# Bounding the number of indirect DMAs in flight on the Pool queue, in the row sort and in the output scatter

A Trainium2 kernel in raw Bass, reviewed for correctness before it was run.

## The reference

~~~python
import numpy as np
import jax
import jax.numpy as jnp
def _softmax(x, axis=-1):
    return jax.nn.softmax(x, axis=axis)
def _gelu(x):
    return jax.nn.gelu(x, approximate=True)
def _silu(x):
    return jax.nn.silu(x)
def _sigmoid(x):
    return jax.nn.sigmoid(x)
def _layernorm(x, axis=-1, eps=1e-05):
    m = jnp.mean(x, axis=axis, keepdims=True)
    v = jnp.var(x, axis=axis, keepdims=True)
    return (x - m) / jnp.sqrt(v + eps)
def _scatter_add(tgt, idx, src, axis=0):
    return tgt.at[idx].add(src)
def _segment_sum(src, seg, n):
    return jax.ops.segment_sum(src, seg, n)
kernel_name = 'mk_macaron_d1_jaxref_r8_4f13b4'
def setup_inputs(seed: int=0):
    np.random.seed(seed)
    _w = jnp.asarray
    def _L0_attn_setup():
        import jax, jax.numpy as jnp
        import numpy as np
        E = 128
        H = 16
        D = E // H
        B = 2
        N = 1024
        CHUNK = 128
        LAYER_IDX = 0
        NUM_LAYERS = 12
        EPS = 1e-05
        def _build_slopes(n):
            def po2(m):
                start = 2.0 ** (-2.0 ** (-(np.log2(m) - 3)))
                return [start * start ** i for i in range(m)]
            if np.log2(n).is_integer():
                return po2(n)
            closest = 2 ** int(np.floor(np.log2(n)))
            return po2(closest) + _build_slopes(2 * closest)[0::2][:n - closest]
        def _slope_rate():
            s = np.array(_build_slopes(H), dtype=np.float32)
            s = s * (1.0 - LAYER_IDX / (NUM_LAYERS - 1) + 1e-05)
            return jnp.asarray(s)
        def lightning_attn(q, k, v, s):
            b, h, n, d = q.shape
            nc = n // CHUNK
            idx = jnp.arange(CHUNK, dtype=q.dtype)
            diff = idx[:, None] - idx[None, :]
            mask = jnp.where(diff >= 0, jnp.exp(-s[:, None, None] * diff), 0.0)
            lam_q = jnp.exp(-s[:, None] * (idx + 1.0))
            lam_k = jnp.exp(-s[:, None] * (CHUNK - 1.0 - idx))
            lam_c = jnp.exp(-s * CHUNK)
            def to_chunks(t):
                return t.reshape(b, h, nc, CHUNK, d).transpose(2, 0, 1, 3, 4)
            qc, kc, vc = (to_chunks(q), to_chunks(k), to_chunks(v))
            def step(kv, xs):
                qi, ki, vi = xs
                scores = jnp.einsum('bhid,bhjd->bhij', qi, ki) * mask
                o = jnp.einsum('bhij,bhjd->bhid', scores, vi)
                o = o + lam_q[:, :, None] * jnp.einsum('bhid,bhde->bhie', qi, kv)
                kv = lam_c[:, None, None] * kv + jnp.einsum('bhid,bhie->bhde', ki * lam_k[:, :, None], vi)
                return (kv, o)
            kv0 = jnp.zeros((b, h, d, d), q.dtype)
            _, o = jax.lax.scan(step, kv0, (qc, kc, vc))
            return o.transpose(1, 2, 0, 3, 4).reshape(b, h, n, d)
        key = jax.random.key(seed)
        ks = jax.random.split(key, 8)
        sc = 1.0 / np.sqrt(E)
        return {'x': jax.random.normal(ks[0], (B, N, E), jnp.float32), 'Wq': jax.random.normal(ks[1], (E, E), jnp.float32) * sc, 'Wk': jax.random.normal(ks[2], (E, E), jnp.float32) * sc, 'Wv': jax.random.normal(ks[3], (E, E), jnp.float32) * sc, 'Wo': jax.random.normal(ks[4], (E, E), jnp.float32) * sc, 'gamma': jnp.ones((E,), jnp.float32), 'beta': jnp.zeros((E,), jnp.float32), 'Wg1': jax.random.normal(ks[5], (E, D), jnp.float32) * sc, 'Wg2': jax.random.normal(ks[6], (D, E), jnp.float32) * (1.0 / np.sqrt(D))}
    _L0_attn_in = _L0_attn_setup()
    def _L0_ffn_setup():
        import jax, jax.numpy as jnp
        import numpy as np
        D_MODEL, D_FF, N_EXP = (128, 512, 8)
        key = jax.random.key(seed)
        ks = jax.random.split(key, 8)
        s = lambda fan_in: 1.0 / np.sqrt(fan_in)
        x = jax.random.normal(ks[0], (4, 256, D_MODEL), dtype=jnp.float32)
        Wr = jax.random.uniform(ks[1], (N_EXP, D_MODEL), jnp.float32, -s(D_MODEL), s(D_MODEL))
        br = jax.random.uniform(ks[2], (N_EXP,), jnp.float32, -s(D_MODEL), s(D_MODEL))
        W1 = jax.random.uniform(ks[3], (N_EXP, D_FF, D_MODEL), jnp.float32, -s(D_MODEL), s(D_MODEL))
        b1 = jax.random.uniform(ks[4], (N_EXP, D_FF), jnp.float32, -s(D_MODEL), s(D_MODEL))
        W2 = jax.random.uniform(ks[5], (N_EXP, D_MODEL, D_FF), jnp.float32, -s(D_FF), s(D_FF))
        b2 = jax.random.uniform(ks[6], (N_EXP, D_MODEL), jnp.float32, -s(D_FF), s(D_FF))
        return {'x': x, 'Wr': Wr, 'br': br, 'W1': W1, 'b1': b1, 'W2': W2, 'b2': b2}
    _L0_ffn_in = _L0_ffn_setup()
    _d = {'L0_attn_x': _L0_attn_in['x'], 'L0_attn_Wq': _L0_attn_in['Wq'], 'L0_attn_Wk': _L0_attn_in['Wk'], 'L0_attn_Wv': _L0_attn_in['Wv'], 'L0_attn_Wo': _L0_attn_in['Wo'], 'L0_attn_gamma': _L0_attn_in['gamma'], 'L0_attn_beta': _L0_attn_in['beta'], 'L0_attn_Wg1': _L0_attn_in['Wg1'], 'L0_attn_Wg2': _L0_attn_in['Wg2'], 'L0_ffn_Wr': _L0_ffn_in['Wr'], 'L0_ffn_br': _L0_ffn_in['br'], 'L0_ffn_W1': _L0_ffn_in['W1'], 'L0_ffn_b1': _L0_ffn_in['b1'], 'L0_ffn_W2': _L0_ffn_in['W2'], 'L0_ffn_b2': _L0_ffn_in['b2']}
    _x0 = _d['L0_attn_x']
    _d['L0_attn_x'] = jax.random.normal(jax.random.fold_in(jax.random.key(seed), 1), (4, 1024, 128), dtype=_x0.dtype)
    del _x0
    return _d
def reference(L0_attn_x, L0_attn_Wq, L0_attn_Wk, L0_attn_Wv, L0_attn_Wo, L0_attn_gamma, L0_attn_beta, L0_attn_Wg1, L0_attn_Wg2, L0_ffn_Wr, L0_ffn_br, L0_ffn_W1, L0_ffn_b1, L0_ffn_W2, L0_ffn_b2):
    def _L0_attn_ref(x, Wq, Wk, Wv, Wo, gamma, beta, Wg1, Wg2):
        import jax, jax.numpy as jnp
        import numpy as np
        E = 128
        H = 16
        D = E // H
        B = 2
        N = 1024
        CHUNK = 128
        LAYER_IDX = 0
        NUM_LAYERS = 12
        EPS = 1e-05
        def _build_slopes(n):
            def po2(m):
                start = 2.0 ** (-2.0 ** (-(np.log2(m) - 3)))
                return [start * start ** i for i in range(m)]
            if np.log2(n).is_integer():
                return po2(n)
            closest = 2 ** int(np.floor(np.log2(n)))
            return po2(closest) + _build_slopes(2 * closest)[0::2][:n - closest]
        def _slope_rate():
            s = np.array(_build_slopes(H), dtype=np.float32)
            s = s * (1.0 - LAYER_IDX / (NUM_LAYERS - 1) + 1e-05)
            return jnp.asarray(s)
        def lightning_attn(q, k, v, s):
            b, h, n, d = q.shape
            nc = n // CHUNK
            idx = jnp.arange(CHUNK, dtype=q.dtype)
            diff = idx[:, None] - idx[None, :]
            mask = jnp.where(diff >= 0, jnp.exp(-s[:, None, None] * diff), 0.0)
            lam_q = jnp.exp(-s[:, None] * (idx + 1.0))
            lam_k = jnp.exp(-s[:, None] * (CHUNK - 1.0 - idx))
            lam_c = jnp.exp(-s * CHUNK)
            def to_chunks(t):
                return t.reshape(b, h, nc, CHUNK, d).transpose(2, 0, 1, 3, 4)
            qc, kc, vc = (to_chunks(q), to_chunks(k), to_chunks(v))
            def step(kv, xs):
                qi, ki, vi = xs
                scores = jnp.einsum('bhid,bhjd->bhij', qi, ki) * mask
                o = jnp.einsum('bhij,bhjd->bhid', scores, vi)
                o = o + lam_q[:, :, None] * jnp.einsum('bhid,bhde->bhie', qi, kv)
                kv = lam_c[:, None, None] * kv + jnp.einsum('bhid,bhie->bhde', ki * lam_k[:, :, None], vi)
                return (kv, o)
            kv0 = jnp.zeros((b, h, d, d), q.dtype)
            _, o = jax.lax.scan(step, kv0, (qc, kc, vc))
            return o.transpose(1, 2, 0, 3, 4).reshape(b, h, n, d)
        b, n, e = x.shape
        s = _slope_rate()
        silu = jax.nn.silu
        q = silu(x @ Wq)
        k = silu(x @ Wk)
        v = silu(x @ Wv)
        split = lambda t: t.reshape(b, n, H, D).transpose(0, 2, 1, 3)
        o = lightning_attn(split(q), split(k), split(v), s)
        o = o.transpose(0, 2, 1, 3).reshape(b, n, e)
        mu = jnp.mean(o, axis=-1, keepdims=True)
        var = jnp.var(o, axis=-1, keepdims=True)
        o = (o - mu) * jax.lax.rsqrt(var + EPS) * gamma + beta
        gate = jax.nn.sigmoid(x @ Wg1 @ Wg2)
        return o * gate @ Wo
    def _L0_ffn_ref(x, Wr, br, W1, b1, W2, b2):
        import jax, jax.numpy as jnp
        import numpy as np
        D_MODEL, D_FF, N_EXP = (128, 512, 8)
        B, S, D = x.shape
        xf = x.reshape(-1, D)
        logits = xf @ Wr.T + br
        expert_idx = jnp.argmax(logits, axis=-1)
        h = jax.nn.relu(jnp.einsum('td,efd->etf', xf, W1) + b1[:, None, :])
        y = jnp.einsum('etf,edf->etd', h, W2) + b2[:, None, :]
        out = y[expert_idx, jnp.arange(xf.shape[0])]
        return out.reshape(B, S, D)
    x = L0_attn_x
    x = x + 0.5 * _L0_ffn_ref(_layernorm(x, axis=-1), L0_ffn_Wr, L0_ffn_br, L0_ffn_W1, L0_ffn_b1, L0_ffn_W2, L0_ffn_b2)
    x = x + _L0_attn_ref(_layernorm(x, axis=-1), L0_attn_Wq, L0_attn_Wk, L0_attn_Wv, L0_attn_Wo, L0_attn_gamma, L0_attn_beta, L0_attn_Wg1, L0_attn_Wg2)
    x = x + 0.5 * _L0_ffn_ref(_layernorm(x, axis=-1), L0_ffn_Wr, L0_ffn_br, L0_ffn_W1, L0_ffn_b1, L0_ffn_W2, L0_ffn_b2)
    return x
_drawn_inputs = setup_inputs
def setup_inputs(seed=0):
    import zlib
    import numpy as np
    out = dict(_drawn_inputs(seed))
    spreads = {'L0_attn_gamma': (1.0, 0.2), 'L0_attn_beta': (0.0, 0.1)}
    factors = {'L0_ffn_b1': 2.772}
    for name, (base, spread) in spreads.items():
        noise = np.random.default_rng([zlib.crc32(name.encode()), seed]).standard_normal(out[name].shape)
        drawn = base * np.exp(spread * noise) if base else spread * noise
        out[name] = jnp.asarray(drawn.astype(out[name].dtype))
    for name, factor in factors.items():
        out[name] = (out[name] * factor).astype(out[name].dtype)
    return out
~~~

## The kernel before

This version passed the check below.

Parts that the change does not touch are left out, as marked.

~~~python
from collections import namedtuple
from contextlib import ExitStack
import numpy as np
import concourse.bass as bass
from concourse import mybir
F32 = mybir.dt.float32
BF16 = mybir.dt.bfloat16
I32 = mybir.dt.int32
ALU = mybir.AluOpType
ACT = mybir.ActivationFunctionType
AX_X = mybir.AxisListType.X
P = 128
BATCH, SEQ, D = 4, 1024, 128
STEPS = SEQ // P
TOKEN_TILES = BATCH * STEPS
EXPERTS, FF = 8, 512
FB = FF // P
GROUPS = 2
GROUP_STEPS = STEPS // GROUPS
GROUP_TILES = TOKEN_TILES // GROUPS
SLOT_TILES = GROUP_TILES + EXPERTS - 1
LAYER_TILES = GROUPS * SLOT_TILES
LAYERS = 2
UNITS = LAYERS * GROUPS
NO_TOKEN = BATCH * SEQ
HEADS = 16
HD = D // HEADS
PAIRS = HEADS // 2
UH = HD * HD
UW = HEADS * UH
EPS = 1e-5
ROW = 272
ID_AT = 2 * D
RING = 24
W1_BUFS = 4
LOAD_SEMS = 8
SCATTER_SEMS = 12
ROUND = 1.5 * 2.0 ** 23
RSQRT_MAGIC = float(0x5F3759DF + 0x00800000)
ROOT_3_8 = float(np.sqrt(3 / 8))
CONST = {}
_at = 0
for _name, _width in (("ident", P), ("carry_mask", P), ("decay_q", P), ("decay_k", P), ("decay_c", 1),
                      ("upper", P), ("ones", P), ("not_first", EXPERTS * GROUP_TILES),
                      ("prefer", EXPERTS), ("slot_tile", SLOT_TILES), ("token", TOKEN_TILES)):
    CONST[_name] = (_at, _width)
    _at += _width
CONST_W = _at
Step = namedtuple("Step", "n par")
BIAS_W = FF + D
def step(k):
    return Step(k, k % 2)
def wait(eng, sem, value):
    if value > 0:
        eng.wait_ge(sem, value)
class Chain:
    def __init__(self, eng, sem):
        self.eng, self.sem, self.k = eng, sem, 0
    def link(self, ins):
        self.k += 1
        ins.then_inc(self.sem, 1)
        self.eng.wait_ge(self.sem, self.k)
def build(nc, x, w1t, bias, w2t, wrt, br, wqkv, wg1t, wg2, wo, gamma, beta, decay, const, out):
    with ExitStack() as ctx:
        def sb(name, shape, dt=F32):
            return ctx.enter_context(nc.sbuf_tensor(name, shape, dt))
        def pb(name, shape=(P, 512)):
            return ctx.enter_context(nc.psum_tensor(name, list(shape), F32))
        def sem(name):
            return ctx.enter_context(nc.semaphore(name))
        slots_in = [nc.dram_tensor(f"slots_in{u}", (SLOT_TILES * P, ROW), F32, kind="Internal").ap() for u in range(UNITS)]
        x1 = nc.dram_tensor("x1", (BATCH * SEQ, D), F32, kind="Internal").ap()
        rows = sb("rows", [P, TOKEN_TILES * ROW])
        ring = sb("ring", [P, RING * ROW])
        w1_ring = [sb(f"w1_ring{i}", [P, FF]) for i in range(W1_BUFS)]
        w2_sb = sb("w2_sb", [P, EXPERTS * FF])
        b1_rows = sb("b1_rows", [EXPERTS, FF])
        b1_t = sb("b1_t", [P, EXPERTS * FB])
        b2_sb = sb("b2_sb", [P, EXPERTS * D])
        b1_cur = [sb(f"b1_cur{i}", [P, FB]) for i in range(2)]
        slot_xT = [sb(f"slot_xT{i}", [P, P]) for i in range(2)]
        hT_a, hT_b = ([sb(f"hT_{h}{i}", [P, 2 * P]) for i in range(2)] for h in "ab")
        fill = sb("fill", [P, ROW])
        decay_sb = sb("decay_sb", [P, HEADS * P])
        const_sb = sb("const_sb", [P, CONST_W])
        wr_sb = sb("wr_sb", [P, EXPERTS])
        br_sb = sb("br_sb", [P, EXPERTS])
        wqkv_sb = sb("wqkv_sb", [P, 3 * D])
        wo_sb = sb("wo_sb", [P, D])
        wg_sb = sb("wg_sb", [P, D])
        gb_sb = sb("gb_sb", [P, 2])
        upper_bf = sb("upper_bf", [P, P], BF16)
        ones_bf = sb("ones_bf", [P, P], BF16)
        xn = sb("xn", [P, BATCH * D])
        xnT = [sb(f"xnT{i}", [P, BATCH * P]) for i in range(2)]
        rnT = [sb(f"rnT{i}", [P, BATCH * P]) for i in range(2)]
        qkv = [sb(f"qkv{i}", [P, BATCH * 3 * D]) for i in range(2)]
        gateT = [sb(f"gateT{i}", [P, BATCH * P]) for i in range(2)]
        outer_all = sb("outer_all", [P, 2 * BATCH * UW])
        outer = [outer_all[:, i * BATCH * UW:(i + 1) * BATCH * UW] for i in range(2)]
        kd = [sb(f"kd{i}", [P, BATCH * D]) for i in range(2)]
        qdT = [sb(f"qdT{i}", [P, BATCH * P]) for i in range(2)]
        qS = [sb(f"qS{i}", [P, 512]) for i in range(3)]
        o_in = sb("o_in", [P, BATCH * D])
        o_all = sb("o_all", [P, BATCH * D])
        o_n = sb("o_n", [P, BATCH * D])
        o_nT = sb("o_nT", [P, BATCH * P])
        o_gT = sb("o_gT", [P, BATCH * P])
        wg1_sb, wg2_sb = o_gT[0:HD, 0:D], o_gT[0:HD, D:2 * D]
        carry = sb("carry", [P, BATCH * D])
        carry_new = sb("carry_new", [P, BATCH * D])
        logits = sb("logits", [P, TOKEN_TILES * EXPERTS])
        onehot_bf = sb("onehot_bf", [P, GROUP_TILES * EXPERTS], BF16)
        total = sb("total", [P, GROUP_TILES * EXPERTS])
        upto = sb("upto", [P, GROUP_TILES * EXPERTS])
        place = sb("place", [P, GROUP_TILES * EXPERTS])
        pick = place
        best = sb("best", [P, GROUP_TILES])
        tiles_e = sb("tiles_e", [P, EXPERTS])
        ends_e = sb("ends_e", [P, EXPERTS])
        base_e = sb("base_e", [P, EXPERTS])
        ended = logits[0:1, 0:SLOT_TILES * EXPERTS]
        slot_of_f = sb("slot_of_f", [P, GROUP_TILES])
        owner_f = sb("owner_f", [1, SLOT_TILES])
        owner_ff = sb("owner_ff", [1, LAYER_TILES], I32)
        owner_d = sb("owner_d", [1, LAYER_TILES], I32)
        owner_fb = sb("owner_fb", [1, LAYER_TILES], I32)
        slot_of = [sb(f"slot_of{u}", [P, GROUP_TILES], I32) for u in range(UNITS)]
        AHEAD, OUTPUT, ROUTED = 0, BATCH, 2 * BATCH
        LN_W = max(3 * BATCH, GROUP_TILES)
        st = sb("st", [P, LN_W, 6])
        mean2, var, yy, tt, uu = (sb(n, [P, LN_W]) for n in ("mean2", "var", "yy", "tt", "uu"))
        rstd = [sb(f"rstd{i}", [P, LN_W]) for i in range(2)]
        shift = [sb(f"shift{i}", [P, LN_W]) for i in range(2)]
        bank = [pb(f"bank{i}") for i in range(8)]
        def cst(name, rows_=P):
            a, w = CONST[name]
            return const_sb[0:rows_, a:a + w]
        ident = cst("ident")
        onehot = cst("upper")
        per_batch = lambda ap, w=D: ap.rearrange("p (b d) -> p b d", b=BATCH)
        rows_v = rows[:, :].rearrange("p (t w) -> p t w", w=ROW)
        row_of = lambda t: rows[:, t * ROW:(t + 1) * ROW]
        x_of = lambda t: rows[:, t * ROW:t * ROW + D]
        n_of = lambda t: rows[:, t * ROW + D:t * ROW + 2 * D]
        x_of_step = lambda s: rows_v[:, s * BATCH:(s + 1) * BATCH, 0:D]
        in_ring = lambda G, lo=0, hi=ROW: ring[:, G % RING * ROW + lo:G % RING * ROW + hi]
        ids_in_ring = lambda G: in_ring(G, ID_AT, ID_AT + 1).bitcast(I32)
        x_loaded = [sem(f"x_loaded{c}") for c in range(STEPS)]
        const_loaded, decay_loaded = sem("const_loaded"), sem("decay_loaded")
        router_loaded, attn_w_loaded = sem("router_loaded"), sem("attn_w_loaded")
        w2_loaded, b1_loaded, b2_loaded = sem("w2_loaded"), sem("b1_loaded"), sem("b2_loaded")
        fill_ready, ids_ready = sem("fill_ready"), sem("ids_ready")
        slots_filled = [sem(f"slots_filled{u}") for u in range(UNITS)]
        bf_ready, wg_ready, wg_copied = sem("bf_ready"), sem("wg_ready"), sem("wg_copied")
        by_unit = lambda name: [sem(f"{name}{u}") for u in range(UNITS)]
        rnT_ready, rnT_copied, rows_kept = sem("rnT_ready"), sem("rnT_copied"), sem("rows_kept")
        logits_ready, logits_added = sem("logits_ready"), sem("logits_added")
        logits_added0 = [sem(f"logits_added0_{g}") for g in range(GROUPS)]
        ln_chain0 = [sem(f"ln_chain0_{g}") for g in range(GROUPS)]
        route_chain, onehot_ready, counts_ready, counts_read, slots_known, owners_known = (
            by_unit("route_chain"), by_unit("onehot_ready"), by_unit("counts_ready"), by_unit("counts_read"),
            by_unit("slots_known"), by_unit("owners_known"))
        rows_sorted = by_unit("rows_sorted")
        slot_loaded = [sem(f"slot_loaded{r}") for r in range(LOAD_SEMS)]
        scattered = [sem(f"scattered{r}") for r in range(SCATTER_SEMS)]
        w1_loaded = [sem(f"w1_loaded{r}") for r in range(W1_BUFS)]
        xT_ready, xT_copied, b1_copied = sem("xT_ready"), sem("xT_copied"), sem("b1_copied")
        up_a, up_b, relu_a, relu_b = sem("up_a"), sem("up_b"), sem("relu_a"), sem("relu_b")
        down_done, biased, y_done = sem("down_done"), sem("biased"), sem("y_done")
        ln_chain, ln_ready, xn_done, xnT_ready, xnT_copied = (
            sem("ln_chain"), sem("ln_ready"), sem("xn_done"), sem("xnT_ready"), sem("xnT_copied"))
        qkv_ready, qkv_done, gate_ready, gate_done = sem("qkv_ready"), sem("qkv_done"), sem("gate_ready"), sem("gate_done")
        outer_done, kd_done, qT_ready, qdT_done = sem("outer_done"), sem("kd_done"), sem("qT_ready"), sem("qdT_done")
        state_ready, qS_done, o_in_done = sem("state_ready"), sem("qS_done"), sem("o_in_done")
        inter_ready, o_done, delta_ready, delta_copied, carry_done = (
            sem("inter_ready"), sem("o_done"), sem("delta_ready"), sem("delta_copied"), sem("carry_done"))
        on_done, onT_ready, onT_copied, gated, wo_ready, res_done = (
            sem("on_done"), sem("onT_ready"), sem("onT_copied"), sem("gated"),
            sem("wo_ready"), sem("res_done"))
        b2_halved, carry_aged = sem("b2_halved"), sem("carry_aged")
        delta_masked = sem("delta_masked")
        first_outer_done, table_loaded = sem("first_outer_done"), sem("table_loaded")
        WARM0, WARM1 = 3, 4
        TURNS = range(-1, STEPS)
        ln_turn = lambda k: max(k + 1, 0)
        EARLY_SCATTERS = 6
        ROUTE_TURN = GROUP_STEPS - 1 + 3
        xT_bank, bank_a, bank_b, y_bank = bank[0], bank[1], bank[2], bank[6]
        counts_bank = bank[5]
        router_bank = [bank[4], bank[7]]
        SMALL = 11
        wait_scattered = lambda eng, G: eng.wait_ge(scattered[G % SCATTER_SEMS], 16 * (G // SCATTER_SEMS + 1))
        layer_of = lambda G: G // LAYER_TILES
        unit_of = lambda G: G // SLOT_TILES
        first_of_unit = lambda G: G % SLOT_TILES == 0
        def outer_product(eng, n, half, b):
            w = HEADS // 2
            at = b * 3 * D + half * w * HD
            k_ = qkv[n % 2][:, at + D:at + D + w * HD].unsqueeze(2).to_broadcast([P, w * HD, HD])
            v_ = (qkv[n % 2][:, at + 2 * D:at + 2 * D + w * HD].rearrange("p (h e) -> p h e", e=HD)
                  .unsqueeze(2).to_broadcast([P, w, HD, HD]))
            u_ = outer[n % 2][:, b * UW + half * w * UH:b * UW + (half + 1) * w * UH]
            return eng.tensor_tensor(u_.rearrange("p (h d e) -> p h d e", d=HD, e=HD),
                                     k_.rearrange("p (h d) e -> p h d e", d=HD), v_, ALU.mult)
        block = ctx.enter_context(nc.Block())
        @block.sync
        def _(sp):
            by_step = lambda ap: ap.rearrange("(b c p) d -> p c b d", b=BATCH, p=P)
            x_v, x1_v = by_step(x), by_step(x1)
            for c in range(STEPS):
                sp.dma_start(x_of_step(c), x_v[:, c]).then_inc(x_loaded[c], 16)
            def fill_slots(u):
                sp.dma_start(slots_in[u].rearrange("(p t) w -> p t w", p=P),
                             fill[:, :].unsqueeze(1).to_broadcast([P, SLOT_TILES, ROW])).then_inc(slots_filled[u], 16)
            sp.wait_ge(fill_ready, 3)
            fill_slots(0)
            fill_slots(1)
            def load_slot(G):
                u = unit_of(G)
                if first_of_unit(G):
                    sp.wait_ge(rows_sorted[u], 16 * GROUP_TILES)
                if G >= RING:
                    wait_scattered(sp, G - RING)
                at = (G - u * SLOT_TILES) * P
                sp.dma_start(in_ring(G), slots_in[u][at:at + P, :]).then_inc(slot_loaded[G % LOAD_SEMS], 16)
            def load_w1(G):
                if first_of_unit(G):
                    sp.wait_ge(owners_known[unit_of(G)], 1)
                k = G % LAYER_TILES
                e = sp.value_load(owner_ff[0:1, k:k + 1], min_val=0, max_val=(EXPERTS - 1) * FF)
                wait(sp, up_b, G - W1_BUFS + 1)
                sp.dma_start(w1_ring[G % W1_BUFS][:, :], w1t[:, bass.ds(e, FF)]).then_inc(w1_loaded[G % W1_BUFS], 16)
            def load_x1(c):
                sp.dma_start(x_of_step(c), x1_v[:, c]).then_inc(x_loaded[c], 16)
            SLOTS_AHEAD, W1_AHEAD, X1_AT = 6, 3, 32
            def loads(first, end, hooks):
                for G in range(first - SLOTS_AHEAD, end):
                    if G in hooks:
                        hooks[G]()
                    if G + SLOTS_AHEAD < end:
                        load_slot(G + SLOTS_AHEAD)
                    if first <= G + W1_AHEAD < end:
                        load_w1(G + W1_AHEAD)
            def first_group_back():
                for G in range(SLOT_TILES):
                    wait_scattered(sp, G)
                for c in range(GROUP_STEPS):
                    load_x1(c)
            loads(0, LAYER_TILES, {X1_AT: first_group_back})
            for G in range(SLOT_TILES, LAYER_TILES):
                wait_scattered(sp, G)
            for c in range(GROUP_STEPS, STEPS):
                load_x1(c)
            fill_slots(2)
            fill_slots(3)
            loads(LAYER_TILES, LAYERS * LAYER_TILES, {})
            for G in range(LAYERS * LAYER_TILES - SCATTER_SEMS, LAYERS * LAYER_TILES):
                wait_scattered(sp, G)
        @block.gpsimd
        def _(pool):
            pool.memset(fill[:, 0:ID_AT], 0.0).then_inc(fill_ready, 1)
            pool.memset(fill[:, ID_AT + 1:ROW], 0.0).then_inc(fill_ready, 1)
            pool.memset(fill[:, ID_AT:ID_AT + 1].bitcast(I32), NO_TOKEN).then_inc(fill_ready, 1)
            pool.memset(rows_v[:, :, ID_AT + 1:ROW], 0.0).then_inc(ids_ready, 1)
            pool.memset(carry[:, :], 0.0).then_inc(carry_done, 1)
            def sort_rows(u):
                pool.wait_ge(rows_kept, (u + 1) * GROUP_STEPS)
                pool.wait_ge(ids_ready, 2)
                pool.wait_ge(slots_known[u], 1)
                pool.wait_ge(slots_filled[u], 16)
                for t in range(GROUP_TILES):
                    pool.indirect_dma_start(
                        slots_in[u], bass.IndirectOffsetOnAxis(ap=slot_of[u][:, t:t + 1], axis=0),
                        row_of(u % GROUPS * GROUP_TILES + t), None).then_inc(rows_sorted[u], 16)
            def scatter(first, end):
                for G in range(first, end):
                    pool.wait_ge(y_done, G + 1)
                    if G >= SCATTER_SEMS:
                        wait_scattered(pool, G - SCATTER_SEMS)
                    pool.indirect_dma_start(
                        x1 if layer_of(G) == 0 else out, bass.IndirectOffsetOnAxis(ap=ids_in_ring(G), axis=0),
                        in_ring(G, 0, D), None, bounds_check=NO_TOKEN - 1,
                        oob_is_err=False).then_inc(scattered[G % SCATTER_SEMS], 16)
            def decay_keys(n):
                pool.wait_ge(qkv_done, BATCH * (n + 1))
                wait(pool, delta_ready, n - 1)
                pool.tensor_tensor(per_batch(kd[n % 2][:, :]),
                                   qkv[n % 2][:, :].rearrange("p (b w) -> p b w", b=BATCH)[:, :, D:2 * D],
                                   cst("decay_k").unsqueeze(1).to_broadcast([P, BATCH, D]), ALU.mult).then_inc(kd_done, 1)
            def update_carry(n):
                pool.wait_ge(delta_copied, n + 1)
                pool.tensor_tensor(per_batch(carry_new[:, :]), per_batch(carry_new[:, :]),
                                   cst("carry_mask").unsqueeze(1).to_broadcast([P, BATCH, D]),
                                   ALU.mult).then_inc(delta_masked, 1)
                pool.wait_ge(delta_masked, n + 1)
                pool.wait_ge(carry_aged, n + 1)
                pool.tensor_tensor(carry[:, :], carry[:, :], carry_new[:, :], ALU.add).then_inc(carry_done, 1)
            def outer_products(n):
                pool.wait_ge(qkv_done, BATCH * (n + 1))
                wait(pool, state_ready, PAIRS * (n - 1))
                for h in range(2):
                    if n > 0 or h > 0:
                        for b in range(BATCH):
                            last = outer_product(pool, n, h, b)
                        last.then_inc(outer_done, 1)
            sort_rows(0)
            sort_rows(1)
            scatter(0, LAYER_TILES)
            for n in range(STEPS):
                outer_products(n)
                if n + 1 < STEPS:
                    decay_keys(n)
                if n > 0:
                    update_carry(n - 1)
            sort_rows(2)
            scatter(LAYER_TILES, LAYER_TILES + EARLY_SCATTERS)
            sort_rows(3)
            scatter(LAYER_TILES + EARLY_SCATTERS, LAYERS * LAYER_TILES)
        @block.scalar
        def _(act):
            act.dma_start(const_sb[:, :], const).then_inc(const_loaded, 16)
            act.dma_start(wr_sb[:, :], wrt).then_inc(router_loaded, 16)
            act.dma_start(br_sb[:, :], br.partition_broadcast(P)).then_inc(router_loaded, 16)
            act.wait_ge(const_loaded, 16)
            nc.scalar.activation(gateT[0][:, 0:1], cst("decay_c"), ACT.Silu).then_inc(table_loaded, 1)
            act.wait_ge(x_loaded[GROUP_STEPS - 1], 16)
            by_expert_in = bias.rearrange("(e w) -> e w", w=BIAS_W)
            act.dma_start(b1_rows[:, :], by_expert_in[:, 0:FF]).then_inc(b1_loaded, 16)
            for dst, src in ((wqkv_sb[:, :], wqkv), (wo_sb[:, :], wo), (wg1_sb, wg1t), (wg2_sb, wg2)):
                act.dma_start(dst, src).then_inc(attn_w_loaded, 16)
            act.dma_start(gb_sb[:, 0:1], gamma).then_inc(attn_w_loaded, 16)
            act.dma_start(gb_sb[:, 1:2], beta).then_inc(attn_w_loaded, 16)
            act.dma_start(b2_sb[:, :].rearrange("p (e d) -> p e d", d=D),
                          by_expert_in[:, FF:BIAS_W].partition_broadcast(P)).then_inc(b2_loaded, 16)
            act.dma_start(w2_sb[:, :], w2t).then_inc(w2_loaded, 16)
            act.dma_start(decay_sb[:, :], decay).then_inc(decay_loaded, 16)
            def normalise(dst, src, par, col, done):
                for b in range(BATCH):
                    nc.scalar.activation(dst[:, b * D:(b + 1) * D], src(b), ACT.Identity,
                                         bias=shift[par][:, col + b:col + b + 1],
                                         scale=rstd[par][:, col + b:col + b + 1]).then_inc(done, 1)
            def route_copy(r, par, src):
                act.wait_ge(rnT_ready, r + 1)
                wait(act, logits_ready, r - 1)
                nc.scalar.activation(rnT[par][:, :], src[:, :], ACT.Copy).then_inc(rnT_copied, 1)
            def expert_pass(l, between):
                base, end = l * LAYER_TILES, (l + 1) * LAYER_TILES
                def copy_xT(G):
                    act.wait_ge(xT_ready, G + 1)
                    wait(act, up_b, G - 1)
                    nc.scalar.activation(slot_xT[G % 2][:, :], xT_bank[:, 0:P], ACT.Copy).then_inc(xT_copied, 1)
                def copy_b1(G):
                    if first_of_unit(G):
                        act.wait_ge(owners_known[unit_of(G)], 1)
                    e = act.value_load(owner_fb[0:1, G - base:G - base + 1], min_val=0, max_val=(EXPERTS - 1) * FB)
                    wait(act, relu_b, G - 1)
                    wait(act, relu_a, G - 1)
                    nc.scalar.activation(b1_cur[G % 2][:, :], b1_t[:, bass.ds(e, FB)], ACT.Copy).then_inc(b1_copied, 1)
                def relu_first(G):
                    act.wait_ge(up_a, G + 1)
                    act.wait_ge(b1_copied, G + 1)
                    wait(act, down_done, G - 1)
                    for f in range(2):
                        last = nc.scalar.activation(hT_a[G % 2][:, f * P:(f + 1) * P], bank_a[:, f * P:(f + 1) * P], ACT.Relu,
                                                    bias=b1_cur[G % 2][:, f:f + 1])
                    last.then_inc(relu_a, 1)
                for G in range(base - 1, end):
                    if G - base in between:
                        between[G - base]()
                    if G + 1 < end:
                        copy_b1(G + 1)
                        copy_xT(G + 1)
                    if G >= base:
                        relu_first(G)
            def attn_front(s):
                act.wait_ge(xnT_ready, s.n + 1)
                wait(act, gate_ready, s.n - 1)
                nc.scalar.activation(xnT[s.par][:, :], bank[5][:, :], ACT.Copy).then_inc(xnT_copied, 1)
                if s.n >= 2:
                    age_carry(s.n - 2)
                wait(act, qS_done, PAIRS * (s.n - 1))
                wait(act, outer_done, 2 * (s.n - 1) - 1)
                if s.n == 2:
                    act.wait_ge(first_outer_done, 1)
                wait(act, kd_done, s.n - 1)
                wait(act, delta_ready, s.n - 1)
                for b in range(BATCH):
                    act.wait_ge(qkv_ready, BATCH * s.n + b + 1)
                    nc.scalar.activation(qkv[s.par][:, b * 3 * D:(b + 1) * 3 * D], bank[3 + b % 2][:, 0:3 * D],
                                         ACT.Silu).then_inc(qkv_done, 1)
            def gate_tanh(s):
                act.wait_ge(gate_ready, s.n + 1)
                wait(act, gated, s.n - 1)
                nc.scalar.activation(gateT[s.par][:, :], bank[6][:, :], ACT.Tanh, scale=0.5).then_inc(gate_done, 1)
            def normalise_output(k):
                act.wait_ge(ln_ready, ln_turn(k) + 1)
                wait(act, onT_ready, k - 1)
                normalise(o_n, lambda b: o_all[:, b * D:(b + 1) * D], k % 2, OUTPUT, on_done)
            def output_copy(k):
                act.wait_ge(onT_ready, k)
                wait(act, gated, k - 1)
                nc.scalar.activation(o_nT[:, :], bank[3][:, :], ACT.Identity, bias=gb_sb[:, 1:2],
                                     scale=gb_sb[:, 0:1]).then_inc(onT_copied, 1)
            def normalise_routed(k):
                act.wait_ge(ln_ready, ln_turn(k) + 1)
                for b in range(BATCH):
                    t, col = (k - 2) * BATCH + b, ROUTED + b
                    last = nc.scalar.activation(n_of(t), x_of(t), ACT.Identity,
                                                bias=shift[k % 2][:, col:col + 1], scale=rstd[k % 2][:, col:col + 1])
                last.then_inc(rows_kept, 1)
            def age_carry(k):
                act.wait_ge(delta_ready, k + 1)
                act.wait_ge(carry_done, k + 1)
                act.wait_ge(inter_ready, k + 1)
                nc.scalar.activation(carry[:, :], carry[:, :], ACT.Copy, scale=cst("decay_c")).then_inc(carry_aged, 1)
                nc.scalar.activation(carry_new[:, :], bank[6][:, :], ACT.Copy).then_inc(delta_copied, 1)
            def normalise_ahead(n, par, col):
                wait(act, xnT_ready, n)
                normalise(xn, lambda b: x_of(n * BATCH + b), par, col, xn_done)
            def first_ahead(n):
                act.wait_ge(ln_ready, 1)
                normalise_ahead(n, 0, n * BATCH)
            def attention(k):
                if k + 1 < STEPS:
                    attn_front(step(k + 1))
                else:
                    age_carry(k - 1)
                if 0 <= k - 3:
                    route_copy(STEPS + k - 3, step(k - 3).par, bank[4])
                if k >= 0:
                    gate_tanh(step(k))
                    act.wait_ge(ln_ready, ln_turn(k) + 1)
                if 0 <= k - 1:
                    normalise_output(k)
                if 0 <= k - 1:
                    output_copy(k)
                if 0 <= k and k + 2 < STEPS:
                    normalise_ahead(k + 2, k % 2, AHEAD)
                if 0 <= k - 2:
                    normalise_routed(k)
            def normalise_step(r):
                for b in range(BATCH):
                    t, col = r * BATCH + b, (r - GROUP_STEPS) * BATCH + b
                    last = nc.scalar.activation(n_of(t), x_of(t), ACT.Identity, bias=shift[1][:, col:col + 1],
                                                scale=rstd[1][:, col:col + 1])
                last.then_inc(rows_kept, 1)
            act.wait_ge(table_loaded, 1)
            for r in range(GROUP_STEPS):
                route_copy(r, r % 2, bank[r % 2])
            act.wait_ge(ln_chain0[1], SMALL + 2)
            act.wait_ge(rows_kept, GROUP_STEPS)
            normalise_step(GROUP_STEPS)
            for r in range(GROUP_STEPS, STEPS):
                if r + 1 < STEPS:
                    normalise_step(r + 1)
                route_copy(r, r % 2, bank[r % 2])
            act.wait_ge(wg_ready, 1)
            nc.scalar.activation(wg_sb[:, :], bank[7][:, 0:D], ACT.Copy)
            nc.scalar.activation(b1_t[:, :].rearrange("p (e f) -> p f e", f=FB),
                                 bank[7][:, D:D + EXPERTS * FB].rearrange("p (f e) -> p f e", f=FB),
                                 ACT.Copy).then_inc(wg_copied, 1)
            act.wait_ge(wg_copied, 1)
            expert_pass(0, {41: lambda: first_ahead(0), 44: lambda: first_ahead(1)})
            act.wait_ge(attn_w_loaded, 16 * 6)
            for k in TURNS:
                attention(k)
            expert_pass(1, {
                1: lambda: route_copy(STEPS + 5, 1, bank[4]), 2: lambda: normalise_output(8),
                3: lambda: output_copy(8), 4: lambda: normalise_routed(8),
                6: lambda: route_copy(STEPS + 6, 0, bank[4]), 9: lambda: normalise_routed(9),
                11: lambda: route_copy(STEPS + 7, 1, bank[4])})
        @block.vector
        def _(dve):
            def tile_stats(col, src, tiles=BATCH):
                for b in range(tiles):
                    last = nc.vector.bn_stats(st[:, col + b, :], src(b))
                return last
            def small(i, lo, hi, par, chain, base, ready):
                c = slice(lo, hi)
# ... lines 481 to 536 left out
            def route_choose(u):
                chain, g, n = chains[u], u % GROUPS, n_counts
                if u < GROUPS:
                    dve.wait_ge(logits_added0[g], 1)
                else:
# ... lines 542 to 574 left out
            def route_owners(u):
                chain, g = chains[u], u % GROUPS
                part = slice(g * SLOT_TILES, (g + 1) * SLOT_TILES)
                ended_v = ended.rearrange("p (j e) -> p j e", e=EXPERTS)
# ... lines 579 to 723 left out
            route_stats(1)
            for g in range(GROUPS):
                dve.wait_ge(logits_ready, (g + 1) * GROUP_STEPS)
                add_router_bias(g * GROUP_TILES * EXPERTS, router_bank[g], GROUP_TILES, logits_added0[g])
# ... lines 728 to 746 left out
        def _(pe):
# ... lines 748 to 828 left out
            def state_product(s, h):
                if s.n == 0 and h == 0:
                    pe.wait_ge(first_outer_done, 1)
                if s.n > 0 or h >= PAIRS // 2:
# ... lines 833 to 872 left out
            def attention(k):
                cur, nxt = step(k), step(k + 1)
                has_cur, has_nxt = 0 <= k < STEPS, 0 <= k + 1 < STEPS
                for h in range(PAIRS):
                    if has_cur:
                        state_product(cur, h)
                    if h == 0 and 0 <= k - 2 < STEPS:
                        out_product(step(k - 2))
                    if has_nxt:
                        if h == 0 and k >= 0:
                            norm_transpose(nxt)
                        if 1 <= h <= BATCH:
                            project(nxt, h - 1)
                        if h == BATCH + 2:
                            q_transpose(nxt)
                    if has_cur and h == BATCH + 1:
                        gate_product(cur)
                    if 0 <= k - 3 and h == BATCH + 2:
                        route_transpose(step(k - 3))
                if has_cur:
# ... lines 893 to 903 left out
            pe.wait_ge(router_loaded, 32)
            for g in range(GROUPS):
                for k in range(GROUP_STEPS + 1):
                    r = g * GROUP_STEPS + k
# ... lines 908 to 926 left out
            pe.wait_ge(w2_loaded, 16)
            pe.wait_ge(rows_sorted[0], 16 * GROUP_TILES)
            keep_warm_by_columns(WARM1)
            expert_pass(0, {42: lambda: norm_transpose(step(0))})
# ... lines 931 to 950 left out
def constants():
# ... lines 952 to 956 left out
    parts = {
# ... lines 958 to 964 left out
        "not_first": np.tile((np.arange(EXPERTS * GROUP_TILES) % GROUP_TILES != 0)[None, :], (P, 1)),
        "prefer": np.tile((EXPERTS - np.arange(EXPERTS))[None, :], (P, 1)),
        "token": i[:, None] + P * (np.arange(STEPS)[:, None] + STEPS * np.arange(BATCH)[None, :]).reshape(1, -1),
        "slot_tile": np.tile(np.arange(SLOT_TILES)[None, :], (P, 1)),
# ... lines 969 to 971 left out
def kernel(**inputs):
# ... lines 973 to 995 left out
    args = [nc.dram_tensor(k, v.shape, mybir.dt.from_np(v.dtype), kind="ExternalInput").ap() for k, v in arrays.items()]
    out = nc.dram_tensor("out_x", (BATCH * SEQ, D), F32, kind="ExternalOutput").ap()
# ... lines 998 to 1001 left out
~~~

## The change

The Pool queue issues sixteen row-sorting indirect DMAs per unit and one scatter per slot tile, and these share the DMA engines with slot and weight loads. The change keeps about two of them outstanding, so that a burst does not delay the loads that feed the expert passes. In `sort_rows`, the second group of each layer waits on `rows_sorted[u]` before each DMA from the third onward. In `scatter`, the wait moves from `SCATTER_SEMS` tiles back to `IN_FLIGHT = 2` tiles back, and the twelve rotating semaphores stay.

~~~diff
--- before.py
+++ after.py
@@ -34,8 +34,9 @@
 RING = 24
 W1_BUFS = 4
 LOAD_SEMS = 8
 SCATTER_SEMS = 12
+IN_FLIGHT = 2
 ROUND = 1.5 * 2.0 ** 23
 RSQRT_MAGIC = float(0x5F3759DF + 0x00800000)
 ROOT_3_8 = float(np.sqrt(3 / 8))
 CONST = {}
@@ -269,16 +270,18 @@
                 pool.wait_ge(ids_ready, 2)
                 pool.wait_ge(slots_known[u], 1)
                 pool.wait_ge(slots_filled[u], 16)
                 for t in range(GROUP_TILES):
+                    if u % GROUPS == 1 and t > 1:
+                        pool.wait_ge(rows_sorted[u], 16 * (t - 1))
                     pool.indirect_dma_start(
                         slots_in[u], bass.IndirectOffsetOnAxis(ap=slot_of[u][:, t:t + 1], axis=0),
                         row_of(u % GROUPS * GROUP_TILES + t), None).then_inc(rows_sorted[u], 16)
             def scatter(first, end):
                 for G in range(first, end):
                     pool.wait_ge(y_done, G + 1)
-                    if G >= SCATTER_SEMS:
-                        wait_scattered(pool, G - SCATTER_SEMS)
+                    if G >= IN_FLIGHT:
+                        wait_scattered(pool, G - IN_FLIGHT)
                     pool.indirect_dma_start(
                         x1 if layer_of(G) == 0 else out, bass.IndirectOffsetOnAxis(ap=ids_in_ring(G), axis=0),
                         in_ring(G, 0, D), None, bounds_check=NO_TOKEN - 1,
                         oob_is_err=False).then_inc(scattered[G % SCATTER_SEMS], 16)
~~~

## The check

The check is the build for the chip, then a run in the instruction-level simulator with its race detector on. The run must end, and the outputs must be finite and agree with the reference within bounds. The ways it can end:

A. it passes
B. a data race: two accesses to the same memory (SBUF, PSUM or DRAM) that nothing orders, a PSUM bank conflict among them
C. a semaphore race: a wait that different increments can meet, or an increment or clear that is not ordered with a wait and can change what the wait sees
D. deadlock or hang: instructions wait on each other for ever, whether the build finds the cycle, the simulator stops, or the run times out
E. NaN or inf turns up in an output or on the way
F. wrong values: finite, but they differ from the reference by more than the check allows
G. a read of memory that was never written or still holds another tile's data, or an access out of bounds
H. the build refuses the kernel: no space, an operand or instruction that the hardware rules do not allow, or a check of the builder such as low-precision accumulation
I. the chip stops the program with an error

## The review, before the run

Only Pool waits change. No buffer, address, shape, dtype or arithmetic is touched, so the questions are semaphore counts, ordering and progress.

**Scatter, counts.** Tile G increments `scattered[G % 12]` by 16, and the wait for tile G-2 is `16 * ((G-2) // 12 + 1)`. The next increment of that semaphore comes from G+10, which Pool has not issued. The count can therefore come only from G-2 and earlier tiles of its residue.

The old wait for G-12 also kept each semaphore to one DMA in flight. It is still implied, because Pool waited for G-12 when it issued G-10. The calls cover 0..45, 46..51 and 52..91 without a gap, so G=46 waits for 44 and G=52 waits for 50. Safe.

**SP's waits on the same semaphores.** These are `load_slot` at G-24, `first_group_back`, the layer boundary and the last twelve tiles. The increments of each semaphore are still serialised by Pool's own waits, now more tightly. Safe.

**Progress.** Pool's new waits are for DMAs it has already issued, which need nothing further from Pool. `sort_rows(1)` ends later, but nothing it awaits depends on its own end. No cycle.

**Data.** The `rows`, `slot_of`, `ring`, `slots_in` and `x1` accesses keep their old orderings. `load_slot` still waits for `16 * GROUP_TILES` = 256, the full sum. Row ids and bounds checks are unchanged. Safe.

**Sort, units 1 and 3.** This is the place that deserves the least trust. All sixteen DMAs of a unit increment one semaphore, `rows_sorted[u]`. Before the change, the visible waits on it were for the full 256, which only all sixteen DMAs together can meet. The new line is `pool.wait_ge(rows_sorted[u], 16 * (t - 1))`.

- At t=2, DMAs 0 and 1 have been issued with nothing between them, and Pool waits for 16. Together they will contribute 32.
- The Trainium skill's DMA page says that a transfer runs on up to 16 engines that finish independently and that each posts its own +1. It says that two DMAs in flight on one semaphore can fill a count meant for the first.
- Ten increments from DMA 0 and six from DMA 1 reach 16 with neither complete. A wholly finished DMA 1 does the same.
- At t=3 the wait is for 32, with up to 48 increments possible from DMAs 0, 1 and 2. The ambiguity repeats through t=15, where the wait is for 224 and 240 have been issued.
- Being on the same Pool queue does not settle it, because completion is not ordered between DMAs.

No data depends on these partial waits, since the destination rows are disjoint and readers take the full count. Values would stay right. The fault is that the wait has no definite producer, which a detector checking semaphores can reject without any corrupted byte.

The rest of the kernel avoids this form throughout. `x_loaded` has one semaphore per step. `slot_loaded` has eight: `load_slot(G+6)` follows a wait `up_b >= G-1`, so tile G-2, exactly eight back, has been consumed. `w1_loaded` rotates with its four buffers. The old scatter wait at `SCATTER_SEMS` served the same rule. `attn_w_loaded` and `router_loaded` take several DMAs, but the waits shown are for the full sums, 96 and 32.

The suspicion would close if the detector treats DMAs of one Pool queue as completing in order. No line of code shows that. Waiting for `16 * t` (one in flight), or alternating between two semaphores, would have been unambiguous.

**Numerics, NaN, build.** Nothing changes, and `wait_ge` on Pool is already used everywhere.

Chances: A 25%, B 3%, C 67%, D 2%, E 0.5%, F 1%, G 0.5%, H 0.5%, I 0.5%.

Forecast: C.

## The result

The version failed with a semaphore race.

~~~text
SemaphoreRace: Pool (I-1562) waits for semaphore $158 rows_sorted1 >= 16, which can be met by Pool (I-1556) (incremented it to 16) and also by Pool (I-1559) (incremented it to 32): on hardware the wait may pass after either.
~~~

## The repair

A later version passed the same check. Against the failing version:

~~~diff
--- before.py
+++ after.py
@@ -157,18 +157,19 @@
         by_unit = lambda name: [sem(f"{name}{u}") for u in range(UNITS)]
         rnT_ready, rnT_copied, rows_kept = sem("rnT_ready"), sem("rnT_copied"), sem("rows_kept")
         logits_ready, logits_added = sem("logits_ready"), sem("logits_added")
         logits_added0 = [sem(f"logits_added0_{g}") for g in range(GROUPS)]
         ln_chain0 = [sem(f"ln_chain0_{g}") for g in range(GROUPS)]
         route_chain, onehot_ready, counts_ready, counts_read, slots_known, owners_known = (
             by_unit("route_chain"), by_unit("onehot_ready"), by_unit("counts_ready"), by_unit("counts_read"),
             by_unit("slots_known"), by_unit("owners_known"))
         rows_sorted = by_unit("rows_sorted")
+        odd_rows_sorted = {u: sem(f"odd_rows_sorted{u}") for u in range(UNITS) if u % GROUPS == 1}
         slot_loaded = [sem(f"slot_loaded{r}") for r in range(LOAD_SEMS)]
         scattered = [sem(f"scattered{r}") for r in range(SCATTER_SEMS)]
         w1_loaded = [sem(f"w1_loaded{r}") for r in range(W1_BUFS)]
         xT_ready, xT_copied, b1_copied = sem("xT_ready"), sem("xT_copied"), sem("b1_copied")
         up_a, up_b, relu_a, relu_b = sem("up_a"), sem("up_b"), sem("relu_a"), sem("relu_b")
         down_done, biased, y_done = sem("down_done"), sem("biased"), sem("y_done")
         ln_chain, ln_ready, xn_done, xnT_ready, xnT_copied = (
             sem("ln_chain"), sem("ln_ready"), sem("xn_done"), sem("xnT_ready"), sem("xnT_copied"))
         qkv_ready, qkv_done, gate_ready, gate_done = sem("qkv_ready"), sem("qkv_done"), sem("gate_ready"), sem("gate_done")
@@ -214,19 +215,23 @@
             def fill_slots(u):
                 sp.dma_start(slots_in[u].rearrange("(p t) w -> p t w", p=P),
                              fill[:, :].unsqueeze(1).to_broadcast([P, SLOT_TILES, ROW])).then_inc(slots_filled[u], 16)
             sp.wait_ge(fill_ready, 3)
             fill_slots(0)
             fill_slots(1)
             def load_slot(G):
                 u = unit_of(G)
                 if first_of_unit(G):
-                    sp.wait_ge(rows_sorted[u], 16 * GROUP_TILES)
+                    if u % GROUPS == 1:
+                        sp.wait_ge(rows_sorted[u], 16 * GROUP_TILES // 2)
+                        sp.wait_ge(odd_rows_sorted[u], 16 * GROUP_TILES // 2)
+                    else:
+                        sp.wait_ge(rows_sorted[u], 16 * GROUP_TILES)
                 if G >= RING:
                     wait_scattered(sp, G - RING)
                 at = (G - u * SLOT_TILES) * P
                 sp.dma_start(in_ring(G), slots_in[u][at:at + P, :]).then_inc(slot_loaded[G % LOAD_SEMS], 16)
             def load_w1(G):
                 if first_of_unit(G):
                     sp.wait_ge(owners_known[unit_of(G)], 1)
                 k = G % LAYER_TILES
                 e = sp.value_load(owner_ff[0:1, k:k + 1], min_val=0, max_val=(EXPERTS - 1) * FF)
@@ -265,23 +270,24 @@
             pool.memset(fill[:, ID_AT:ID_AT + 1].bitcast(I32), NO_TOKEN).then_inc(fill_ready, 1)
             pool.memset(rows_v[:, :, ID_AT + 1:ROW], 0.0).then_inc(ids_ready, 1)
             pool.memset(carry[:, :], 0.0).then_inc(carry_done, 1)
             def sort_rows(u):
                 pool.wait_ge(rows_kept, (u + 1) * GROUP_STEPS)
                 pool.wait_ge(ids_ready, 2)
                 pool.wait_ge(slots_known[u], 1)
                 pool.wait_ge(slots_filled[u], 16)
                 for t in range(GROUP_TILES):
-                    if u % GROUPS == 1 and t > 1:
-                        pool.wait_ge(rows_sorted[u], 16 * (t - 1))
+                    done = odd_rows_sorted[u] if u % GROUPS == 1 and t % 2 == 1 else rows_sorted[u]
+                    if u % GROUPS == 1:
+                        wait(pool, done, 16 * (t // 2))
                     pool.indirect_dma_start(
                         slots_in[u], bass.IndirectOffsetOnAxis(ap=slot_of[u][:, t:t + 1], axis=0),
-                        row_of(u % GROUPS * GROUP_TILES + t), None).then_inc(rows_sorted[u], 16)
+                        row_of(u % GROUPS * GROUP_TILES + t), None).then_inc(done, 16)
             def scatter(first, end):
                 for G in range(first, end):
                     pool.wait_ge(y_done, G + 1)
                     if G >= IN_FLIGHT:
                         wait_scattered(pool, G - IN_FLIGHT)
                     pool.indirect_dma_start(
                         x1 if layer_of(G) == 0 else out, bass.IndirectOffsetOnAxis(ap=ids_in_ring(G), axis=0),
                         in_ring(G, 0, D), None, bounds_check=NO_TOKEN - 1,
                         oob_is_err=False).then_inc(scattered[G % SCATTER_SEMS], 16)
~~~

## Which parts matter

Each of these was run through the same check:

- only the part of the repair at lines 166 to 166 (from `slot_loaded = [sem(f"slot_loaded{r}") for r in range(LOAD_SEMS)]`) of the failing version: failed with a semaphore race, as before
- the repair without its part at lines 223 to 223 (from `sp.wait_ge(rows_sorted[u], 16 * GROUP_TILES)`) of the failing version: deadlocked ("DeadlockException: Deadlock detected! / simulate(): machine quiescent with 5 timeline(s) still parked — deadlock: /   core 0 I-1710: parked on SemWait { wait: SyncWait { sync_type: semaphore, id: 196, ant_name: Some("y_done"), wait_mode: sem_ge_imm, wait_value: Some(20), wait_reg: None }, receive_overhead_ns: 8 }")
- the repair without its part at lines 274 to 278 (from `if u % GROUPS == 1 and t > 1:`) of the failing version: failed with a semaphore race, as before

## Why

The fault is the new wait inside `sort_rows`: `pool.wait_ge(rows_sorted[u], 16 * (t - 1))`. All sixteen DMAs of a unit end in `.then_inc(rows_sorted[u], 16)`, so the wait counts increments on one shared semaphore.

The message names `rows_sorted1 >= 16`, so u is 1. The wait value is 16 only when t is 2. At that point Pool has issued two DMAs on this semaphore, t=0 and t=1, with no wait between them because the guard is `t > 1`.

The message gives the two increments as reaching 16 and 32. Those are the first and second on this semaphore, so they belong to t=0 and t=1. Nothing makes t=0 land first, so either DMA can meet the wait.

The form repeats up to t=15, where the wait is for 224 and 240 has been issued. The tool printed only the first case. Unit 3 runs the same lines, but no run shows it failing separately.

The repair gives the odd t of units 1 and 3 their own semaphore and waits with `wait(pool, done, 16 * (t // 2))`. At t=2 only t=0 has been issued on `rows_sorted[u]`, for a total of 16. At t=3 only t=1 has been issued on `odd_rows_sorted[u]`.

At t=15 the wait is for 112, and t=1 to t=13 make seven DMAs, or 112. Each of these waits now asks for all that has been issued on its semaphore, so it can be met in only one way. Two DMAs may still be outstanding, each alone on its semaphore. That cures the ambiguity and does not merely hide it.

The runs of parts agree. With the sort part left out, the race remains. The declaration of `odd_rows_sorted` alone also leaves it; that line only supplies the name.

The change in `load_slot` does not remove the race, but the repair cannot run without it. With the odd increments moved, `rows_sorted[1]` can reach only 8 × 16 = 128. The old SP line still asks for `16 * GROUP_TILES` = 256.

In SP's code order, trip G=17 of `loads` calls `load_slot(23)`, the first slot of unit 1, before `load_w1(20)`. SP therefore parks there, and the weights of tile 20 are never requested. Pool's `sort_rows(1)` lies before `scatter(0, LAYER_TILES)` and its own waits can all be met, so Pool goes on into the scatters.

The printed wait `y_done` >= 20 matches `pool.wait_ge(y_done, G + 1)` at G=19. On this reading Pool waits for tile 19, whose completion is held up behind an SP that waits for 256. The link from the missing weights of tile 20 to tile 19's `y_done` runs through left-out PE code, and four of the five parked timelines are not printed. That link is inferred.

The `IN_FLIGHT` change in `scatter` has nothing to do with the failure. The repair keeps it unchanged and passes. There each of the twelve semaphores has at most one DMA in flight.

A single semaphore with a wait for `16 * t` would also ask for everything issued, at the price of one DMA in flight. That was not run.

## On a chip

No wrong data is to be expected: no access relies on the partial waits, and `load_slot` waits for the full 256. The Trainium skill's page "DMA: Bandwidth & Descriptors" says that engines finish independently and that two DMAs in flight on one semaphore can fill each other's count, so on a chip the wait could pass with neither DMA complete. The intended limit of two in flight would then not hold; this rests on that page and the code, not on a chip run.

## The review in hindsight

The review was right in letter and place. The deciding step was to count at the first throttled trip: "At t=2, DMAs 0 and 1 have been issued with nothing between them, and Pool waits for 16. Together they will contribute 32." The tool's message has the same wait value and the same two increments.

It also separated this from data safety by noting that the readers take the full count, and it cleared the scatter by showing one DMA in flight per semaphore. The passing repair keeps that scatter change.

One small gap lies in its remedy. It says that "alternating between two semaphores, would have been unambiguous", but not that SP's wait for `16 * GROUP_TILES` must then be split too. The run without that part deadlocked, and 8 × 16 = 128 against 256 would have shown it.

## What to carry to other kernels

When a throttle is added to a run of DMAs that share one semaphore, compare each wait value with everything issued on that semaphore so far. Where nothing orders the completions of those DMAs, a wait for less than the full sum can be met by more than one of them, even on one queue and even if no data depends on it. Give each in-flight slot its own semaphore. When increments move to a new semaphore, recount every other wait on the old one, or a consumer may wait for a total that never comes.
